# Moving the partial-sum adds of the seven-product MLP slots from the Vector engine into PSUM: bank assignment, copies, waits and counts

A Trainium2 kernel in raw Bass, reviewed for correctness before it was run.

## The reference

~~~python
import numpy as np
import jax
import jax.numpy as jnp
def _softmax(x, axis=-1):
    return jax.nn.softmax(x, axis=axis)
def _gelu(x):
    return jax.nn.gelu(x, approximate=True)
def _silu(x):
    return jax.nn.silu(x)
def _sigmoid(x):
    return jax.nn.sigmoid(x)
def _layernorm(x, axis=-1, eps=1e-05):
    m = jnp.mean(x, axis=axis, keepdims=True)
    v = jnp.var(x, axis=axis, keepdims=True)
    return (x - m) / jnp.sqrt(v + eps)
def _scatter_add(tgt, idx, src, axis=0):
    return tgt.at[idx].add(src)
def _segment_sum(src, seg, n):
    return jax.ops.segment_sum(src, seg, n)
kernel_name = 'mk_cond_seq_d4_seqx_r4_7df1fe'
def setup_inputs(seed: int=0):
    np.random.seed(seed)
    _w = jnp.asarray
    def _rec_inputs():
        import jax
        import jax.numpy as jnp
        _rk = jax.random.key(seed)
        x = 0.5 + 0.2887 * jax.random.normal(jax.random.fold_in(_rk, 1), (4, 512, 512), jnp.float32)
        _lenS = 512 - jax.random.randint(jax.random.fold_in(_rk, 7), (4,), 0, max(1, 512 // 4) + 1, jnp.int32)
        _lenS2 = 512 - jax.random.randint(jax.random.fold_in(_rk, 8), (4,), 0, max(1, 512 // 4) + 1, jnp.int32)
        itok_B_17_1546 = jax.random.randint(jax.random.fold_in(_rk, 12), (4,), 17, 1547, jnp.int32)
        itok_B_1_2 = jax.random.randint(jax.random.fold_in(_rk, 13), (4,), 1, 3, jnp.int32)
        return (x, itok_B_17_1546, itok_B_1_2, _lenS)
    x, itok_B_17_1546, itok_B_1_2, _lenS = _rec_inputs()
    def _L0_cond_setup():
        import jax, jax.numpy as jnp
        import numpy as np
        B, T, V = (8, 128, 512)
        H = 4 * V
        key = jax.random.key(seed)
        ks = jax.random.split(key, 16)
        s = lambda n: 1.0 / np.sqrt(n)
        inp = {'x': jax.random.uniform(ks[0], (B, T, V), dtype=jnp.float32), 'lens': jax.random.randint(ks[1], (B,), 1, T, dtype=jnp.int64), 'target_codes': jax.random.randint(ks[2], (B,), 0, V, dtype=jnp.int64), 'Wq': jax.random.normal(ks[3], (V, V), jnp.float32) * s(V), 'Wk': jax.random.normal(ks[4], (V, V), jnp.float32) * s(V), 'Wv': jax.random.normal(ks[5], (V, V), jnp.float32) * s(V), 'Wp': jax.random.normal(ks[6], (V, V), jnp.float32) * s(V), 'bp': jnp.zeros((V,), jnp.float32), 'cW1': jax.random.normal(ks[7], (V, H), jnp.float32) * s(V), 'cb1': jnp.zeros((H,), jnp.float32), 'cW2': jax.random.normal(ks[8], (H, V), jnp.float32) * s(H), 'cb2': jnp.zeros((V,), jnp.float32), 'mW1': jax.random.normal(ks[9], (2 * V, H), jnp.float32) * s(2 * V), 'mb1': jnp.zeros((H,), jnp.float32), 'mW2': jax.random.normal(ks[10], (H, V), jnp.float32) * s(H), 'mb2': jnp.zeros((V,), jnp.float32)}
        return inp
    _L0_cond_all = _L0_cond_setup()
    _L0_cond_in = {k: v for k, v in _L0_cond_all.items() if k in ('Wq', 'Wk', 'Wv', 'Wp', 'bp', 'cW1', 'cb1', 'cW2', 'cb2', 'mW1', 'mb1', 'mW2', 'mb2')}
    del _L0_cond_all
    def _L1_cond_setup():
        import jax, jax.numpy as jnp
        import numpy as np
        H = 512
        K = 256
        R = 3
        B = 8
        S = 512
        LN_EPS = 1e-05
        key = jax.random.key(seed)
        ks = jax.random.split(key, 8)
        sd_d = 1.0 / np.sqrt(H)
        sd_u = 1.0 / np.sqrt(K)
        return {'role': jax.random.randint(ks[0], (B,), 0, R), 'hidden_states': jax.random.normal(ks[1], (B, S, H), dtype=jnp.float32), 'W_down': jax.random.uniform(ks[2], (R, H, K), jnp.float32, -sd_d, sd_d), 'b_down': jax.random.uniform(ks[3], (R, K), jnp.float32, -sd_d, sd_d), 'W_up': jax.random.uniform(ks[4], (R, K, H), jnp.float32, -sd_u, sd_u), 'b_up': jax.random.uniform(ks[5], (R, H), jnp.float32, -sd_u, sd_u), 'gamma': jnp.ones((R, H), jnp.float32), 'beta': jnp.zeros((R, H), jnp.float32)}
    _L1_cond_all = _L1_cond_setup()
    _L1_cond_in = {k: v for k, v in _L1_cond_all.items() if k in ('W_down', 'b_down', 'W_up', 'b_up', 'gamma', 'beta')}
    del _L1_cond_all
    def _L2_cond_setup():
        import jax, jax.numpy as jnp
        import numpy as np
        B, T, V = (8, 128, 512)
        H = 4 * V
        key = jax.random.key(seed)
        ks = jax.random.split(key, 16)
        s = lambda n: 1.0 / np.sqrt(n)
        inp = {'x': jax.random.uniform(ks[0], (B, T, V), dtype=jnp.float32), 'lens': jax.random.randint(ks[1], (B,), 1, T, dtype=jnp.int64), 'target_codes': jax.random.randint(ks[2], (B,), 0, V, dtype=jnp.int64), 'Wq': jax.random.normal(ks[3], (V, V), jnp.float32) * s(V), 'Wk': jax.random.normal(ks[4], (V, V), jnp.float32) * s(V), 'Wv': jax.random.normal(ks[5], (V, V), jnp.float32) * s(V), 'Wp': jax.random.normal(ks[6], (V, V), jnp.float32) * s(V), 'bp': jnp.zeros((V,), jnp.float32), 'cW1': jax.random.normal(ks[7], (V, H), jnp.float32) * s(V), 'cb1': jnp.zeros((H,), jnp.float32), 'cW2': jax.random.normal(ks[8], (H, V), jnp.float32) * s(H), 'cb2': jnp.zeros((V,), jnp.float32), 'mW1': jax.random.normal(ks[9], (2 * V, H), jnp.float32) * s(2 * V), 'mb1': jnp.zeros((H,), jnp.float32), 'mW2': jax.random.normal(ks[10], (H, V), jnp.float32) * s(H), 'mb2': jnp.zeros((V,), jnp.float32)}
        return inp
    _L2_cond_all = _L2_cond_setup()
    _L2_cond_in = {k: v for k, v in _L2_cond_all.items() if k in ('Wq', 'Wk', 'Wv', 'Wp', 'bp', 'cW1', 'cb1', 'cW2', 'cb2', 'mW1', 'mb1', 'mW2', 'mb2')}
    del _L2_cond_all
    def _L3_cond_setup():
        import jax, jax.numpy as jnp
        import numpy as np
        B, S, H = (8, 512, 512)
        BN = 256
        E = 3
        LN_EPS = 1e-05
        key = jax.random.key(seed)
        ks = jax.random.split(key, 8)
        stream = jax.random.randint(ks[0], (B,), 0, E, dtype=jnp.int32)
        hidden_states = jax.random.normal(ks[1], (B, S, H), dtype=jnp.float32)
        W_down = jax.random.normal(ks[2], (E, H, BN), dtype=jnp.float32) * 0.02
        b_down = jnp.zeros((E, BN), dtype=jnp.float32)
        W_up = jax.random.normal(ks[3], (E, BN, H), dtype=jnp.float32) * 0.02
        b_up = jnp.zeros((E, H), dtype=jnp.float32)
        ln_w = jnp.ones((E, H), dtype=jnp.float32)
        ln_b = jnp.zeros((E, H), dtype=jnp.float32)
        return {'stream': stream, 'hidden_states': hidden_states, 'W_down': W_down, 'b_down': b_down, 'W_up': W_up, 'b_up': b_up, 'ln_w': ln_w, 'ln_b': ln_b}
    _L3_cond_all = _L3_cond_setup()
    _L3_cond_in = {k: v for k, v in _L3_cond_all.items() if k in ('W_down', 'b_down', 'W_up', 'b_up', 'ln_w', 'ln_b')}
    del _L3_cond_all
    return {'x': x, 'itok_B_17_1546': itok_B_17_1546, 'itok_B_1_2': itok_B_1_2, '_lenS': _lenS, 'L0_cond_Wq': _L0_cond_in['Wq'], 'L0_cond_Wk': _L0_cond_in['Wk'], 'L0_cond_Wv': _L0_cond_in['Wv'], 'L0_cond_Wp': _L0_cond_in['Wp'], 'L0_cond_bp': _L0_cond_in['bp'], 'L0_cond_cW1': _L0_cond_in['cW1'], 'L0_cond_cb1': _L0_cond_in['cb1'], 'L0_cond_cW2': _L0_cond_in['cW2'], 'L0_cond_cb2': _L0_cond_in['cb2'], 'L0_cond_mW1': _L0_cond_in['mW1'], 'L0_cond_mb1': _L0_cond_in['mb1'], 'L0_cond_mW2': _L0_cond_in['mW2'], 'L0_cond_mb2': _L0_cond_in['mb2'], 'L1_cond_W_down': _L1_cond_in['W_down'], 'L1_cond_b_down': _L1_cond_in['b_down'], 'L1_cond_W_up': _L1_cond_in['W_up'], 'L1_cond_b_up': _L1_cond_in['b_up'], 'L1_cond_gamma': _L1_cond_in['gamma'], 'L1_cond_beta': _L1_cond_in['beta'], 'L2_cond_Wq': _L2_cond_in['Wq'], 'L2_cond_Wk': _L2_cond_in['Wk'], 'L2_cond_Wv': _L2_cond_in['Wv'], 'L2_cond_Wp': _L2_cond_in['Wp'], 'L2_cond_bp': _L2_cond_in['bp'], 'L2_cond_cW1': _L2_cond_in['cW1'], 'L2_cond_cb1': _L2_cond_in['cb1'], 'L2_cond_cW2': _L2_cond_in['cW2'], 'L2_cond_cb2': _L2_cond_in['cb2'], 'L2_cond_mW1': _L2_cond_in['mW1'], 'L2_cond_mb1': _L2_cond_in['mb1'], 'L2_cond_mW2': _L2_cond_in['mW2'], 'L2_cond_mb2': _L2_cond_in['mb2'], 'L3_cond_W_down': _L3_cond_in['W_down'], 'L3_cond_b_down': _L3_cond_in['b_down'], 'L3_cond_W_up': _L3_cond_in['W_up'], 'L3_cond_b_up': _L3_cond_in['b_up'], 'L3_cond_ln_w': _L3_cond_in['ln_w'], 'L3_cond_ln_b': _L3_cond_in['ln_b']}
def reference(x, itok_B_17_1546, itok_B_1_2, _lenS, L0_cond_Wq, L0_cond_Wk, L0_cond_Wv, L0_cond_Wp, L0_cond_bp, L0_cond_cW1, L0_cond_cb1, L0_cond_cW2, L0_cond_cb2, L0_cond_mW1, L0_cond_mb1, L0_cond_mW2, L0_cond_mb2, L1_cond_W_down, L1_cond_b_down, L1_cond_W_up, L1_cond_b_up, L1_cond_gamma, L1_cond_beta, L2_cond_Wq, L2_cond_Wk, L2_cond_Wv, L2_cond_Wp, L2_cond_bp, L2_cond_cW1, L2_cond_cb1, L2_cond_cW2, L2_cond_cb2, L2_cond_mW1, L2_cond_mb1, L2_cond_mW2, L2_cond_mb2, L3_cond_W_down, L3_cond_b_down, L3_cond_W_up, L3_cond_b_up, L3_cond_ln_w, L3_cond_ln_b):
    import jax
    import jax.numpy as jnp
    def _L0_cond_ref(x, lens, target_codes, Wq, Wk, Wv, Wp, bp, cW1, cb1, cW2, cb2, mW1, mb1, mW2, mb2):
        import jax, jax.numpy as jnp
        import numpy as np
        B, T, V = (8, 128, 512)
        H = 4 * V
        scale = V ** (-0.5)
        q = x @ Wq
        k = x @ Wk
        v = x @ Wv
        attn = jnp.einsum('btd,bTd->btT', q, k) * scale
        attn = jax.nn.softmax(attn, axis=-1)
        attn_out = jnp.einsum('btT,bTd->btd', attn, v) @ Wp + bp
        target_embed = jax.nn.one_hot(target_codes, V, dtype=x.dtype)[:, None, :]
        cms_out = jax.nn.gelu(attn_out @ cW1 + cb1, approximate=False) @ cW2 + cb2
        cms_out = cms_out + target_embed
        concat = jnp.concatenate([attn_out, cms_out], axis=-1)
        modifier = jax.nn.gelu(concat @ mW1 + mb1, approximate=False) @ mW2 + mb2
        out = jnp.clip(x + cms_out + modifier, 0.0, 1.0)
        return out
    def _L1_cond_ref(role, hidden_states, W_down, b_down, W_up, b_up, gamma, beta):
        import jax, jax.numpy as jnp
        import numpy as np
        H = 512
        K = 256
        R = 3
        B = 8
        S = 512
        LN_EPS = 1e-05
        h = jnp.einsum('bsh,bhk->bsk', hidden_states, W_down[role]) + b_down[role][:, None, :]
        h = jax.nn.gelu(h, approximate=False)
        u = jnp.einsum('bsk,bkh->bsh', h, W_up[role]) + b_up[role][:, None, :]
        y = hidden_states + u
        mean = jnp.mean(y, axis=-1, keepdims=True)
        var = jnp.mean(jnp.square(y - mean), axis=-1, keepdims=True)
        yn = (y - mean) * jax.lax.rsqrt(var + LN_EPS)
        return yn * gamma[role][:, None, :] + beta[role][:, None, :]
    def _L2_cond_ref(x, lens, target_codes, Wq, Wk, Wv, Wp, bp, cW1, cb1, cW2, cb2, mW1, mb1, mW2, mb2):
        import jax, jax.numpy as jnp
        import numpy as np
        B, T, V = (8, 128, 512)
        H = 4 * V
        scale = V ** (-0.5)
        q = x @ Wq
        k = x @ Wk
        v = x @ Wv
        attn = jnp.einsum('btd,bTd->btT', q, k) * scale
        attn = jax.nn.softmax(attn, axis=-1)
        attn_out = jnp.einsum('btT,bTd->btd', attn, v) @ Wp + bp
        target_embed = jax.nn.one_hot(target_codes, V, dtype=x.dtype)[:, None, :]
        cms_out = jax.nn.gelu(attn_out @ cW1 + cb1, approximate=False) @ cW2 + cb2
        cms_out = cms_out + target_embed
        concat = jnp.concatenate([attn_out, cms_out], axis=-1)
        modifier = jax.nn.gelu(concat @ mW1 + mb1, approximate=False) @ mW2 + mb2
        out = jnp.clip(x + cms_out + modifier, 0.0, 1.0)
        return out
    def _L3_cond_ref(stream, hidden_states, W_down, b_down, W_up, b_up, ln_w, ln_b):
        import jax, jax.numpy as jnp
        import numpy as np
        B, S, H = (8, 512, 512)
        BN = 256
        E = 3
        LN_EPS = 1e-05
        Wd = W_down[stream]
        bd = b_down[stream]
        Wu = W_up[stream]
        bu = b_up[stream]
        g = ln_w[stream]
        b = ln_b[stream]
        residual = hidden_states
        h = jnp.einsum('bsh,bhk->bsk', hidden_states, Wd) + bd[:, None, :]
        h = jax.nn.gelu(h, approximate=False)
        h = jnp.einsum('bsk,bkh->bsh', h, Wu) + bu[:, None, :]
        h = residual + h
        mean = jnp.mean(h, axis=-1, keepdims=True)
        var = jnp.mean(jnp.square(h - mean), axis=-1, keepdims=True)
        h = (h - mean) * jax.lax.rsqrt(var + LN_EPS)
        return h * g[:, None, :] + b[:, None, :]
    x = _L0_cond_ref(x, _lenS, itok_B_17_1546, L0_cond_Wq, L0_cond_Wk, L0_cond_Wv, L0_cond_Wp, L0_cond_bp, L0_cond_cW1, L0_cond_cb1, L0_cond_cW2, L0_cond_cb2, L0_cond_mW1, L0_cond_mb1, L0_cond_mW2, L0_cond_mb2)
    x = _L1_cond_ref(itok_B_1_2, x, L1_cond_W_down, L1_cond_b_down, L1_cond_W_up, L1_cond_b_up, L1_cond_gamma, L1_cond_beta)
    x = _L2_cond_ref(x, _lenS, itok_B_17_1546, L2_cond_Wq, L2_cond_Wk, L2_cond_Wv, L2_cond_Wp, L2_cond_bp, L2_cond_cW1, L2_cond_cb1, L2_cond_cW2, L2_cond_cb2, L2_cond_mW1, L2_cond_mb1, L2_cond_mW2, L2_cond_mb2)
    x = _L3_cond_ref(itok_B_1_2, x, L3_cond_W_down, L3_cond_b_down, L3_cond_W_up, L3_cond_b_up, L3_cond_ln_w, L3_cond_ln_b)
    return x
_drawn_inputs = setup_inputs
def setup_inputs(seed=0):
    import zlib
    import numpy as np
    out = dict(_drawn_inputs(seed))
    spreads = {'L0_cond_bp': (0.0, 0.1),
     'L0_cond_cb1': (0.0, 0.1),
     'L0_cond_cb2': (0.0, 0.1),
     'L0_cond_mb1': (0.0, 0.1),
     'L0_cond_mb2': (0.0, 0.1),
     'L1_cond_gamma': (1.0, 0.2),
     'L1_cond_beta': (0.0, 0.1),
     'L2_cond_bp': (0.0, 0.1),
     'L2_cond_cb1': (0.0, 0.1),
     'L2_cond_cb2': (0.0, 0.1),
     'L2_cond_mb1': (0.0, 0.1),
     'L2_cond_mb2': (0.0, 0.1),
     'L3_cond_b_down': (0.0, 0.1),
     'L3_cond_b_up': (0.0, 0.1),
     'L3_cond_ln_w': (1.0, 0.2),
     'L3_cond_ln_b': (0.0, 0.1)}
    factors = {'L0_cond_Wq': 8.0, 'L0_cond_Wk': 7.988}
    for name, (base, spread) in spreads.items():
        noise = np.random.default_rng([zlib.crc32(name.encode()), seed]).standard_normal(out[name].shape)
        drawn = base * np.exp(spread * noise) if base else spread * noise
        out[name] = jnp.asarray(drawn.astype(out[name].dtype))
    for name, factor in factors.items():
        out[name] = (out[name] * factor).astype(out[name].dtype)
    return out
~~~

## The kernel before

This version passed the check below.

Parts that the change does not touch are left out, as marked.

~~~python
from contextlib import ExitStack
import numpy as np
import concourse.bass as bass
from concourse import mybir
F32, F32R, I32 = mybir.dt.float32, mybir.dt.float32r, mybir.dt.int32
ACT, ALU, AX = mybir.ActivationFunctionType, mybir.AluOpType, mybir.AxisListType
P = 128
D = 512
T = 512
KT = D // P
HID = 2048
HC = 256
MC = HC // P
CH = HID // HC
BATCHES, GROUP, LAYERS, ROLES = 4, 2, 2, 3
ROUNDS = LAYERS * BATCHES // GROUP
EPS = 1e-5
SCALE = float(D) ** -0.5
PIECE = 1024
BLK = 256
STAGE_TILES = 19
BP, CB1, CB2, MB1, MB2 = 0, KT, KT + HID // P, 2 * KT + HID // P, 2 * KT + 2 * HID // P
NVEC = 3 * KT + 2 * HID // P
BD, BU, GA, BE = 0, MC, MC + KT, MC + 2 * KT
NAVEC = MC + 3 * KT
FOLDS = 2 * LAYERS
N_FOLD = 4 * FOLDS
SLOTS = 2 * CH
LASTS = (CH - 1, SLOTS - 1)
M_Y0, M_V0, M_S0, M_Y1, M_V1, M_T0, M_S1 = range(0, 28, KT)
M_O0, M_T1, M_O1 = (28, 29, 34, 35), 30, (36, 37, 38, 39)
M_ATT = 40
S_Y0, S_V0, S_Y1, S_V1, S_P0, S_P1 = range(0, 24, KT)
S_ATT = 24
Q1, Q5, Q6, Q2, Q7, Q4, Q3 = range(7)
PRODUCTS = 7
G1 = (Q1, Q5, Q6, Q2, Q7)
G2 = (Q4, Q3)
BANK = {Q1: 0, Q6: 0, Q7: 0, Q4: 0, Q5: 1, Q3: 1, Q2: 2}
FRESH = (Q1, Q5, Q2)
RING_A = {Q1: 0, Q2: 1, Q7: 2, Q5: 3, Q6: 4, Q4: 10, Q3: 11}
RING_C = {Q1: 5, Q2: 6, Q7: 7, Q5: 8, Q6: 9, Q4: 12, Q3: 13}
RING_D = 14
RING = 18
B11, B21, T1, B22, T2, T3, T4 = range(7)
HI_AT = {B11: 0, B21: 2, T1: 4, B22: 6, T2: 16, T3: 20, T4: 24}
LO_AT = {B11: 8, B21: 10, T1: 12, B22: 14, T2: 18, T3: 22, T4: 26}
OPERAND = {Q1: B11, Q5: T1, Q6: T2, Q2: B21, Q7: T3, Q4: T4, Q3: B22}
XTILES = 28
BUILT = {B11: 1, B21: 2, T1: 3, B22: 4, T2: 5, T3: 6, T4: 7}
BUILDS = 7
CMS_T = {T1: 2, T2: 3, T3: 4, T4: 5}
B12 = 7
ATT_BUILT = {B11: 1, B21: 2, B12: 4, T1: 5, B22: 7, T2: 8, T3: 9, T4: 10}
ATT_BUILDS = 10
ATT_T = {T1: 1, T3: 2, T2: 3, T4: 4}
T_STEPS = 5
PLAIN_PRODUCTS = 6
PLAIN_DONE = (1, 2, 5, 6)
BANK8 = {Q1: 0, Q5: 1, Q2: 2, Q6: 3, Q7: 4, Q4: 5, Q3: 6}
ORDER8 = ((Q1, Q5, Q2, Q6, Q7, Q4, Q3), (Q1, Q2, Q5, Q6, Q7, Q4, Q3))
C11_8, U2_8, C12A_8, U3_8, C22_8, C21_8, C12_8 = range(1, 8)
def counts(first, usual, eighth):
    before, total = [], 0
    for n in range(SLOTS):
        before.append(total)
        total += first if n == 0 else eighth if n == CH else usual
    return before, total
PROD_BEFORE, ROUND_PRODUCTS = counts(PLAIN_PRODUCTS, PRODUCTS, 2 * PRODUCTS)
SNAP_BEFORE, ROUND_SNAPS = counts(0, 3, 1)
COMB_BEFORE, ROUND_COMBS = counts(0, 3, 7)
SPLIT = ((0, 1, 2, 3), (0, 3, 1, 2))
def split_order(n):
    return SPLIT[n in LASTS]
def weight_stream():
    ops, pieces = [], []
    def plain(r, name, at):
        pieces.append(((r, name), at))
        ops.append((r, name))
    def up(r, n, group):
        if group == 0:
            pieces.append(((r, "A", n), n % 2 if n < CH else 0))
            if n >= CH:
                pieces.append(((r, "C", n), 1))
        for part in "A" if n < CH else "AC":
            ops.append((r, part, n, group))
    def down(r, n):
        pieces.append(((r, "D", n), 2))
        ops.append((r, "D", n))
    for r in range(ROUNDS):
        if r == 0:
            for name, at in (("A0", 1), ("A1", 2), ("U0", 0), ("U1", 1)):
# ... lines 93 to 113 left out
OPS, PIECES = weight_stream()
W_AT = {key: N_FOLD + n + 1 for n, key in enumerate(OPS)}
STAGE_OF = dict(PIECES)
LAST_OP = {}
for op_key in OPS:
    LAST_OP[op_key[:3]] = W_AT[op_key]
STAGE_NTH, STAGE_FREE = {}, {}
# ... lines 121 to 125 left out
UPS = [key for key, _ in PIECES if key[1] in ("A", "C")]
SUM_AT = {key: 3 * n for n, key in enumerate(UPS)}
PLAIN_RING = {"P": 5, "A0": 0, "A1": 4, "U0": 8, "U1": 14, "d0": 0, "d1": 4, "u0": 8, "u1": 14}
def build(nc, x_t, codes, roles, fold_w, cms_w, mod_w, ada_w, vecs, avecs, out):
    folded = nc.dram_tensor("folded", (FOLDS, 2, P, PIECE), F32, kind="Internal").ap()
    x_mid = nc.dram_tensor("x_mid", (2, P, GROUP, KT, T), F32, kind="Internal").ap()
    ctx = ExitStack()
    with ctx:
# ... lines 134 to 142 left out
        def sem(name):
            return ctx.enter_context(nc.semaphore(name))
# ... lines 145 to 152 left out
        snap_at = cursor[0]
        snap = place("snap", [P, 3, T])
        lsum = place("lsum", [P, GROUP, T], F32, at=snap_at)
        stage_at = cursor[0]
# ... lines 157 to 178 left out
        bank = [ctx.enter_context(nc.psum_tensor(f"bank{i}", [P, 512], F32)) for i in range(8)]
# ... lines 180 to 193 left out
        cms_t, cms_hi, cms_lo = (sem(n) for n in ("cms_t", "cms_hi", "cms_lo"))
        prod_done, down_done, snapped, combined, gelu_done, h_hi, h_lo, added = (
            sem(n) for n in ("prod_done", "down_done", "snapped", "combined", "gelu_done", "h_hi", "h_lo", "added"))
        res_added, z_ready, z_hi, z_lo = (sem(n) for n in ("res_added", "z_ready", "z_hi", "z_lo"))
# ... lines 198 to 221 left out
        FOLD_ORDER = (0, 2, 1, 3)
# ... lines 223 to 248 left out
        def down_at(r, n, b):
            return ((r * SLOTS + n) * GROUP + b) * KT + KT
        def prod_at(r, n, q):
            return r * ROUND_PRODUCTS + PROD_BEFORE[n] + q + 1
        def plain_at(r, tile):
            return r * ROUND_PRODUCTS + PLAIN_DONE[tile]
        def prod8_at(r, part, q):
            return r * ROUND_PRODUCTS + PROD_BEFORE[CH] + PRODUCTS * part + ORDER8[part].index(q) + 1
        def snap_at_(r, n, which):
            return r * ROUND_SNAPS + SNAP_BEFORE[n] + which + 1
        def comb_at(r, n, which):
            return r * ROUND_COMBS + COMB_BEFORE[n] + which + 1
        def comb8_at(r, which):
            return r * ROUND_COMBS + COMB_BEFORE[CH] + which
        def hidden_at(r, n, tile):
            return (r * SLOTS + n) * 4 + split_order(n).index(tile) + 1
        def gelu_at(r, n, tile):
            order = (0, 1, 2, 3) if n == 0 else (0, 3, 1, 2)
            return (r * SLOTS + n) * 4 + order.index(tile) + 1
        block = ctx.enter_context(nc.Block())
        @block.sync
        def _(sp):
            def load(key, src):
                at = STAGE_OF[key]
                dst = stage_down[:, :] if at == 2 else stage_up[at][:, 0:8, :].rearrange("p k n -> p (k n)")
                sp.wait_ge(w_lo, STAGE_FREE[key])
                sp.dma_start(dst, src).then_inc(stage_in[at], 16)
            def load_attend(r):
                layer = r // 2
# ... lines 278 to 299 left out
            def keep_x(r):
                to = x_mid[r] if r < 2 else out[r - 2]
                done = x_kept if r < 2 else out_done
                for n in range(GROUP * KT):
                    sp.wait_ge(x_final, r * GROUP * KT + n + 1)
                    sp.dma_start(to[:, n // KT, n % KT, :], xs[:, n // KT, n % KT, :]).then_inc(done, 16)
            for q in range(N_FOLD):
                if q >= 4:
# ... lines 308 to 311 left out
            for r in range(ROUNDS):
# ... lines 313 to 331 left out
                if r + 1 < ROUNDS:
                    sp.wait_ge(prod_done, prod_at(r, SLOTS - 1, Q3))
                    sp.dma_start(pc[:, :, :, :], x_t[1] if r == 0 else x_mid[r - 1]).then_inc(x_early, 16)
                    load_attend(r + 1)
# ... lines 336 to 338 left out
        def _(pool):
# ... lines 340 to 355 left out
            def sums(key):
# ... lines 357 to 360 left out
                pool.wait_ge(stage_in[STAGE_OF[key]], 16 * STAGE_NTH[key])
                pool.tensor_tensor(s3_s1, a11_a22, a21, ALU.add).then_inc(sums_ready, 1)
                pool.wait_ge(sums_ready, at + 1)
                pool.tensor_tensor(s[:, 16:19:2, :], s[:, 12:15:2, :], s[:, 0:3:2, :], ALU.add).then_inc(sums_ready, 1)
                pool.wait_ge(sums_ready, at + 2)
                pool.tensor_tensor(s[:, 9:12:2, :], s[:, 16:19:2, :], s[:, 4:7:2, :], ALU.add).then_inc(sums_ready, 1)
            def residual(r, batch):
                for n in range(KT * batch, KT * (batch + 1)):
# ... lines 369 to 374 left out
                    pool.wait_ge(added, added_at(r, CH - 1, b, k))
                    pool.tensor_tensor(xs[:, b, k, :], xs[:, b, k, :], pc[:, b, k, :], ALU.add).then_inc(res_added, 1)
            for r in range(ROUNDS):
                for n in range(1, SLOTS):
# ... lines 379 to 386 left out
        def _(pe):
# ... lines 388 to 436 left out
            def attend(r):
# ... lines 438 to 450 left out
                for m in range(KT):
                    if r == 0:
                        pe.wait_ge(fold_raw, 12 + KT)
                    elif m >= 2:
                        pe.wait_ge(centred, before * GROUP * KT + (m - 1) * KT)
                    project_v(0, m, bank[V0_BANKS[m]][:, :])
# ... lines 457 to 486 left out
                for m in range(KT):
                    pe.wait_ge(attn_f, e0 + m + 1)
                    attended(1, m, bank[4 + m][:, :], yp_hi, yp_lo,
                             (lambda k: pe.wait_ge(at_lo, s0 + S_P1 + k + 1)) if m == 0 else None)
            def operand(src, blocks, q):
                return [(ring[:, 0, blocks[q] * BLK + j * P:blocks[q] * BLK + (j + 1) * P],
                         ring[:, 1, blocks[q] * BLK + j * P:blocks[q] * BLK + (j + 1) * P],
                         src[:, HI_AT[OPERAND[q]] + j, :], src[:, LO_AT[OPERAND[q]] + j, :]) for j in range(2)]
            def product(r, n, q):
                parts = operand(xa, RING_A, q)
                if n >= CH:
                    parts += operand(vc, RING_C, q)
                def operand_ready(k):
                    if n == 1 and k == 0:
                        pe.wait_ge(attn_lo, r * ATT_BUILDS + ATT_BUILT[OPERAND[q]])
                    if n > CH and k == 2 and q in (G1[0], G2[0]):
                        pe.wait_ge(w_lo, W_AT[r, "C", n, int(q in G2)])
                tile(bank[BANK[q]][:, :], parts, prod_done, operand_ready, start=q in FRESH)
            def up_plain(r):
                def weights(m, k):
                    at = PLAIN_RING["P"] * BLK + (2 * k + m) * P
                    return ring[:, 0, at:at + P], ring[:, 1, at:at + P]
                pe.wait_ge(w_lo, W_AT[r, "P"])
                pe.wait_ge(attn_lo, r * ATT_BUILDS + ATT_BUILT[B21])
                for m in range(2):
                    tile(bank[m][:, :], [(*weights(m, 2 * half + j), xa[:, HI_AT[blk] + j, :], xa[:, LO_AT[blk] + j, :])
                                         for half, blk in enumerate((B11, B21)) for j in range(2)], prod_done)
                pe.wait_ge(attn_lo, r * ATT_BUILDS + ATT_BUILT[B12])
                for m in range(2):
                    tile(bank[2 + m][:, :], [(*weights(m, j), ph_hi[:, 2 + j, :], ph_lo[:, 2 + j, :]) for j in range(2)], prod_done)
                pe.wait_ge(attn_lo, r * ATT_BUILDS + ATT_BUILT[B22])
                for m in range(2):
                    tile(bank[2 + m][:, :], [(*weights(m, 2 + j), xa[:, HI_AT[B22] + j, :], xa[:, LO_AT[B22] + j, :])
                                             for j in range(2)], prod_done, start=False)
            def up_parted(r):
                n = CH
                pe.wait_ge(w_lo, W_AT[r, "A", n, 1])
                pe.wait_ge(gelu_done, gelu_at(r, n - 1, 1))
                for q in ORDER8[0]:
                    if q == Q5:
                        pe.wait_ge(combined, comb_at(r, n - 1, 2))
                    if BANK8[q] >= 4:
                        pe.wait_ge(added, added_at(r, n - 1, 1, BANK8[q] - 4))
                    tile(bank[BANK8[q]][:, :], operand(xa, RING_A, q), prod_done)
                pe.wait_ge(w_lo, W_AT[r, "C", n, 1])
                for q in ORDER8[1]:
                    pe.wait_ge(cms_lo, r * BUILDS + BUILT[OPERAND[q]])
                    tile(bank[BANK8[q]][:, :], operand(vc, RING_C, q), prod_done, start=False)
            def up_first(r, n):
                pe.wait_ge(w_lo, W_AT[r, "A", n, 0])
                if n == 1:
                    pe.wait_ge(gelu_done, gelu_at(r, 0, 0))
                elif n == CH + 1:
                    pe.wait_ge(snapped, snap_at_(r, CH, 0))
                else:
                    pe.wait_ge(gelu_done, gelu_at(r, n - 1, 1))
                product(r, n, Q1)
                if n == 1:
                    pe.wait_ge(gelu_done, gelu_at(r, 0, 1))
                elif n == CH + 1:
                    pe.wait_ge(combined, comb8_at(r, C22_8))
                else:
                    pe.wait_ge(combined, comb_at(r, n - 1, 2))
                product(r, n, Q5)
                pe.wait_ge(snapped, snap_at_(r, n, 0))
                product(r, n, Q6)
                if n == 1:
                    pe.wait_ge(gelu_done, gelu_at(r, 0, 2))
                product(r, n, Q2)
                pe.wait_ge(snapped, snap_at_(r, n, 1))
                product(r, n, Q7)
            def up_second(r, n):
                pe.wait_ge(w_lo, W_AT[r, "A", n, 1])
                pe.wait_ge(snapped, snap_at_(r, n, 2))
                product(r, n, Q4)
                pe.wait_ge(combined, comb_at(r, n, 1))
                product(r, n, Q3)
            def down(r, n, b):
                if b == 0:
                    pe.wait_ge(w_lo, W_AT[r, "D", n])
                else:
                    pe.wait_ge(h_lo, hidden_at(r, n, 2))
                    pe.wait_ge(h_lo, hidden_at(r, n, 3))
                if n == CH and b == 0:
                    pe.wait_ge(combined, comb8_at(r, C12_8))
                for m in range(KT):
                    if n or b:
                        pe.wait_ge(added, added_at(r, n, b, m) - KT)
                    tile(bank[4 + m][:, :],
                         [(ring[:, 0, (RING_D * BLK + k * D + m * P):(RING_D * BLK + k * D + (m + 1) * P)],
                           ring[:, 1, (RING_D * BLK + k * D + m * P):(RING_D * BLK + k * D + (m + 1) * P)],
                           ph_hi[:, MC * b + k, :], ph_lo[:, MC * b + k, :]) for k in range(MC)],
                         down_done,
                         (lambda k: pe.wait_ge(h_lo, hidden_at(r, n, k))) if b == 0 and m == 0 else None)
            def mlp(r):
                for n in range(SLOTS):
                    if n == 0:
# ... lines 584 to 645 left out
        def _(act):
            def split_hi(key):
# ... lines 648 to 650 left out
                else:
                    act.wait_ge(stage_in[STAGE_OF[piece]], 16 * STAGE_NTH[piece])
                act.activation(ring_part(key, 0), staged(key), ACT.Copy).then_inc(w_hi, 1)
            def up_hi(r, n, group):
                for part in "A" if n < CH else "AC":
                    split_hi((r, part, n, group))
            def plain_hi(at, src, dst):
                for m in range(KT):
                    act.wait_ge(att_done, at + m + 1)
                    act.activation(dst(m), src(m), ACT.Copy).then_inc(at_hi, 1)
            def exps(r, b, banks):
                for m in range(KT):
# ... lines 663 to 666 left out
            def x_split(r, b):
                src = xs if r == 0 else pc
                if r:
                    act.wait_ge(x_early, 16 * r)
                for k in range(0, KT, 2):
                    act.activation(xa[:, 4 * b + k:4 * b + k + 2, :], src[:, b, k:k + 2, :], ACT.Copy).then_inc(x_hi, 1)
            def operand_hi(t, blk, src, done, j=0, n=2):
                act.activation(block_hi(t, blk, j, n), src, ACT.Copy).then_inc(done, 1)
            V0_BANKS = (6, 7, 4, 5)
            def attend(r):
# ... lines 677 to 710 left out
                for k in range(2):
                    attn(1, k)
                    act.wait_ge(attn_f, f0 + KT + k + 1)
                    act.activation(ph_hi[:, 2 + k, :], pc[:, 1, k, :], ACT.Copy).then_inc(attn_hi, 1)
                act.wait_ge(attn_t, t0 + ATT_T[T1])
                operand_hi(xa, T1, pc[:, 0, 0:2, :], attn_hi)
# ... lines 717 to 721 left out
            def slot0(r):
                t0 = r * len(ATT_T)
                def turn(tile):
                    act.wait_ge(prod_done, plain_at(r, tile))
                    act.activation(raw[:, tile, :], bank[tile][:, :], ACT.Gelu, bias=hidden_bias(r, 0, tile % 2)).then_inc(gelu_done, 1)
                turn(0)
                hidden_hi(r, 0, 0)
# ... lines 729 to 737 left out
            def slot8(r):
                n = CH
                act.wait_ge(prod_done, prod8_at(r, 1, Q1))
                act.activation(snap[:, 0, :], bank[BANK8[Q1]][:, :], ACT.Copy).then_inc(snapped, 1)
                split_hi((r, "A", n + 1, 0))
                act.wait_ge(combined, comb8_at(r, C11_8))
                gelu(r, n, 0, raw[:, 0, :])
                hidden_hi(r, n, 0)
                act.wait_ge(prod_done, prod8_at(r, 1, Q7))
                split_hi((r, "C", n + 1, 0))
                split_hi((r, "A", n + 1, 1))
                act.wait_ge(combined, comb8_at(r, C22_8))
                gelu(r, n, 3, raw[:, 3, :])
                act.wait_ge(combined, comb8_at(r, C21_8))
                gelu(r, n, 1, raw[:, 1, :])
                hidden_hi(r, n, 1)
                act.wait_ge(combined, comb8_at(r, C12_8))
                gelu(r, n, 2, raw[:, 2, :])
                split_hi((r, "C", n + 1, 1))
            def cms_build(r):
                t0 = r * T_STEPS
                act.wait_ge(added, added_at(r, CH - 1, 0, 3))
                operand_hi(vc, B11, pc[:, 0, 0:2, :], cms_hi)
                operand_hi(vc, B21, pc[:, 0, 2:4, :], cms_hi)
                act.wait_ge(cms_t, t0 + CMS_T[T1])
                operand_hi(vc, T1, raw[:, 0:2, :], cms_hi)
                act.wait_ge(added, added_at(r, CH - 1, 1, 3))
                operand_hi(vc, B22, pc[:, 1, 2:4, :], cms_hi)
                act.wait_ge(cms_t, t0 + CMS_T[T2])
                operand_hi(vc, T2, raw[:, 2:4, :], cms_hi)
                act.wait_ge(cms_t, t0 + CMS_T[T3])
                act.wait_ge(res_added, r * GROUP * KT + KT)
                operand_hi(vc, T3, raw[:, 0:2, :], cms_hi)
                act.wait_ge(cms_t, t0 + CMS_T[T4])
                act.wait_ge(res_added, r * GROUP * KT + 2 * KT)
                act.wait_ge(cms_lo, r * BUILDS + BUILT[B22])
                operand_hi(vc, T4, raw[:, 2:4, :], cms_hi)
            def take(r, n, which, q):
                act.wait_ge(prod_done, prod_at(r, n, q))
                act.activation(snap[:, which, :], bank[0][:, :], ACT.Copy).then_inc(snapped, 1)
            def hidden_bias(r, n, m):
                at = CB1 + MC * n + m if n < CH else MB1 + MC * (n - CH) + m
                return vec[:, r // 2, at:at + 1]
            def gelu(r, n, tile, src):
                act.activation(raw[:, tile, :], src, ACT.Gelu, bias=hidden_bias(r, n, tile % 2),
                               scale=-1.0 if tile % 2 else 1.0).then_inc(gelu_done, 1)
            def hidden_hi(r, n, tile):
                act.wait_ge(gelu_done, gelu_at(r, n, tile))
                act.activation(ph_hi[:, tile, :], raw[:, tile, :], ACT.Copy).then_inc(h_hi, 1)
            def slot(r, n):
                first, last = n in (0, CH), n in LASTS
                if not first:
                    if n - 1 not in (0, CH):
                        act.wait_ge(down_done, down_at(r, n - 2, 1))
                    hidden_hi(r, n - 1, 2)
                    hidden_hi(r, n - 1, 3)
                take(r, n, 0, Q1)
                if not first:
                    split_hi((r, "D", n - 1))
                take(r, n, 1, Q6)
                act.wait_ge(combined, comb_at(r, n, 0))
                gelu(r, n, 0, raw[:, 0, :])
                take(r, n, 2, Q7)
                if n + 1 < SLOTS:
                    up_hi(r, n + 1, 0)
                else:
                    split_hi((r, "d0"))
                    split_hi((r, "d1"))
                act.wait_ge(combined, comb_at(r, n, 1))
                gelu(r, n, 3, raw[:, 3, :])
                if not first:
                    act.wait_ge(down_done, down_at(r, n - 1, 0))
                hidden_hi(r, n, 0)
                if last:
                    act.wait_ge(down_done, down_at(r, n - 1, 1))
                    hidden_hi(r, n, 3)
                    split_hi((r, "D", n))
                act.wait_ge(prod_done, prod_at(r, n, Q4))
                gelu(r, n, 1, bank[0][:, :])
                hidden_hi(r, n, 1)
                act.wait_ge(combined, comb_at(r, n, 2))
                gelu(r, n, 2, raw[:, 2, :])
                if last:
                    hidden_hi(r, n, 2)
                act.wait_ge(prod_done, prod_at(r, n, Q3))
                if n + 1 < SLOTS:
                    up_hi(r, n + 1, 1)
                else:
                    split_hi((r, "u0"))
            def adapt(r):
                z0 = r * GROUP * KT
                for b in range(GROUP):
                    for k in range(KT):
                        act.wait_ge(z_ready, z0 + KT * b + k + 1)
                        act.activation(half_hi(vc, b, k), xs[:, b, k, :], ACT.Copy).then_inc(z_hi, 1)
                act.wait_ge(down_done, down_at(r, SLOTS - 1, 1))
                split_hi((r, "u1"))
                for j in range(GROUP * MC):
                    act.wait_ge(ada_done, r * 12 + j + 1)
                    row = 2 * r + j // MC
                    act.activation(raw[:, j, :], bank[j][:, :], ACT.Gelu,
                                   bias=avec[:, row, BD + j % MC:BD + j % MC + 1]).then_inc(ada_raw, 1)
                    act.wait_ge(ada_raw, r * GROUP * MC + j + 1)
                    act.activation(ph_hi[:, j, :], raw[:, j, :], ACT.Copy).then_inc(ada_hi, 1)
                if r + 1 < ROUNDS:
                    x_split(r + 1, 0)
# ... lines 844 to 847 left out
            def norm_sums(r, what):
                for b in range(GROUP):
                    act.wait_ge(sum_step, r * 12 + 6 * what + 3 * b + 3)
                    act.activation(ls_hi(b), lsum[:, b, :], ACT.Copy).then_inc(ls_hi_ready, 1)
            def norm_squares(r):
                for n in range(GROUP * KT):
                    act.wait_ge(centred, r * GROUP * KT + n + 1)
                    if n % KT >= 2:
                        act.wait_ge(sum_step, r * 12 + 6 + 3 * (n // KT) + n % KT - 1)
                    elif n >= KT:
                        act.wait_ge(sum_step, r * 12 + 6 + 3)
                    act.activation(raw[:, n % 2, :], xs[:, n // KT, n % KT, :], ACT.Square).then_inc(squared, 1)
# ... lines 860 to 863 left out
            def fold_hi(f):
                if f >= 2:
                    act.wait_ge(fold_done, KT * (f - 1))
                for n, q in enumerate(FOLD_ORDER):
                    act.wait_ge(fold_in[n], 16 * (f + 1))
                    act.activation(fold_piece(f, q)[0], fold_stage(n), ACT.Copy).then_inc(w_hi, 1)
            def fold_copy(f):
                if f >= 2:
                    act.wait_ge(fold_out[f % 2], 16)
                for m in range(KT):
                    act.wait_ge(fold_done, KT * f + m + 1)
                    act.activation(pc[:, f % 2, m, :], bank[4 * (f % 2) + m][:, :], ACT.Copy).then_inc(fold_raw, 1)
                act.wait_ge(fold_raw, KT * (f + 1))
                act.dma_start(folded[f].rearrange("q p n -> p q n"),
# ... lines 878 to 918 left out
        def _(dve):
# ... lines 920 to 922 left out
            def up_lo(r, n, group):
                for part in "A" if n < CH else "AC":
                    split_lo((r, part, n, group))
            def plain_lo(at, src, hi, lo):
                for m in range(KT):
                    dve.wait_ge(at_hi, at + m + 1)
                    dve.tensor_tensor(lo(m), src(m), f32(hi(m)), ALU.subtract).then_inc(at_lo, 1)
            def softmax(r, b, m_at, banks):
                e0 = r * GROUP * KT
# ... lines 932 to 947 left out
            def x_split(r, b):
                src = xs if r == 0 else pc
                for h, k in enumerate(range(0, KT, 2)):
                    dve.wait_ge(x_hi, 4 * r + 2 * b + h + 1)
                    dve.tensor_tensor(xa[:, 8 + 4 * b + k:8 + 4 * b + k + 2, :], src[:, b, k:k + 2, :],
                                      f32(xa[:, 4 * b + k:4 * b + k + 2, :]), ALU.subtract).then_inc(x_lo, 1)
            def operand_lo(t, blk, src, hi_sem, at, lo_sem, j=0, n=2):
                dve.wait_ge(hi_sem, at)
                dve.tensor_tensor(block_lo(t, blk, j, n), src, f32(block_hi(t, blk, j, n)), ALU.subtract).then_inc(lo_sem, 1)
            def t_one(j, f_sem, f_at, t_sem):
                dve.wait_ge(f_sem, f_at)
# ... lines 959 to 1017 left out
            def slot8(r):
                n = CH
                def combine8(which, q, to, other):
                    dve.wait_ge(prod_done, prod8_at(r, 1, q))
                    dve.tensor_tensor(to, bank[BANK8[q]][:, :], other, ALU.add).then_inc(combined, 1)
                split_lo((r, "A", n + 1, 0))
                dve.wait_ge(cms_lo, (r + 1) * BUILDS)
                dve.wait_ge(snapped, snap_at_(r, n, 0))
                combine8(C11_8, Q2, raw[:, 0, :], snap[:, 0, :])
                combine8(U2_8, Q6, snap[:, 1, :], snap[:, 0, :])
                dve.wait_ge(combined, comb8_at(r, U2_8))
                combine8(C12A_8, Q5, raw[:, 2, :], snap[:, 1, :])
                combine8(U3_8, Q7, snap[:, 2, :], snap[:, 1, :])
                dve.wait_ge(combined, comb8_at(r, U3_8))
                combine8(C22_8, Q5, raw[:, 3, :], snap[:, 2, :])
                hidden_lo(r, n, 0)
                split_lo((r, "C", n + 1, 0))
                combine8(C21_8, Q4, raw[:, 1, :], snap[:, 2, :])
                combine8(C12_8, Q3, raw[:, 2, :], raw[:, 2, :])
                split_lo((r, "A", n + 1, 1))
                hidden_lo(r, n, 1)
                split_lo((r, "C", n + 1, 1))
            def down_add(r, n, b, m):
                dve.wait_ge(down_done, down_at(r, n, b) - KT + m + 1)
                src = bank[4 + m][:, :]
                if n == 0:
                    row = 2 * r + b
                    dve.wait_ge(attn_lo, (r + 1) * ATT_BUILDS)
                    done = dve.tensor_scalar(pc[:, b, m, :], src, cbias[:, row, m:m + 1], None, ALU.add)
                elif n < CH:
                    dve.wait_ge(added, added_at(r, n - 1, b, m))
                    done = dve.tensor_tensor(pc[:, b, m, :], src, pc[:, b, m, :], ALU.add)
                elif n == CH:
                    dve.wait_ge(res_added, r * GROUP * KT + KT * b + m + 1)
                    done = dve.scalar_tensor_tensor(xs[:, b, m, :], src, vec[:, r // 2, MB2 + m:MB2 + m + 1],
                                                    xs[:, b, m, :], ALU.add, ALU.add)
                else:
                    dve.wait_ge(added, added_at(r, n - 1, b, m))
                    done = dve.tensor_tensor(xs[:, b, m, :], src, xs[:, b, m, :], ALU.add)
                done.then_inc(added, 1)
            def combine(r, n, which):
                dve.wait_ge(snapped, snap_at_(r, n, (0, 2, 1)[which]))
                if which == 0:
                    dve.wait_ge(prod_done, prod_at(r, n, Q2))
                    src, s, to = bank[2], 0, 0
                elif which == 1:
                    src, s, to = bank[1], 2, 3
                else:
                    dve.wait_ge(prod_done, prod_at(r, n, Q3))
                    src, s, to = bank[1], 1, 2
                dve.tensor_tensor(raw[:, to, :], src[:, :], snap[:, s, :], ALU.add).then_inc(combined, 1)
            def hidden_lo(r, n, tile):
                dve.wait_ge(h_hi, hidden_at(r, n, tile))
                dve.tensor_tensor(ph_lo[:, tile, :], raw[:, tile, :], f32(ph_hi[:, tile, :]), ALU.subtract).then_inc(h_lo, 1)
            def slot(r, n):
                first, last = n in (0, CH), n in LASTS
                if not first:
                    hidden_lo(r, n - 1, 2)
                    hidden_lo(r, n - 1, 3)
                    split_lo((r, "D", n - 1))
                combine(r, n, 0)
                combine(r, n, 1)
                if not first:
                    down_add(r, n - 1, 0, 0)
                if n + 1 < SLOTS:
                    up_lo(r, n + 1, 0)
                else:
                    split_lo((r, "d0"))
                    split_lo((r, "d1"))
                if not first:
                    for m in range(1, KT):
                        down_add(r, n - 1, 0, m)
                hidden_lo(r, n, 0)
                if last:
                    for m in range(KT):
                        down_add(r, n - 1, 1, m)
                    hidden_lo(r, n, 3)
                    split_lo((r, "D", n))
                    hidden_lo(r, n, 1)
                    combine(r, n, 2)
                    hidden_lo(r, n, 2)
                else:
                    combine(r, n, 2)
                    hidden_lo(r, n, 1)
                    if not first:
                        down_add(r, n - 1, 1, 0)
                if n + 1 < SLOTS:
                    up_lo(r, n + 1, 1)
                else:
                    split_lo((r, "u0"))
                if not last and not first:
                    for m in range(1, KT):
                        down_add(r, n - 1, 1, m)
            def cms_end(r):
                t0, step0, n = r * BUILDS, r * T_STEPS, CH - 1
                for m in range(KT):
                    down_add(r, n, 0, m)
                operand_lo(vc, B11, pc[:, 0, 0:2, :], cms_hi, t0 + 1, cms_lo)
                operand_lo(vc, B21, pc[:, 0, 2:4, :], cms_hi, t0 + 2, cms_lo)
                for j in range(2):
                    down_add(r, n, 1, j)
                    t_one(j, added, added_at(r, n, 1, j), cms_t)
                for j in range(2):
                    down_add(r, n, 1, 2 + j)
# ... lines 1122 to 1148 left out
            def adapt(r, more):
# ... lines 1150 to 1157 left out
                for b in range(GROUP):
                    for k in range(KT):
                        dve.wait_ge(ada_done, r * 12 + 4 + KT * b + k + 1)
                        dve.scalar_tensor_tensor(xs[:, b, k, :], bank[(4 if b == 0 else 0) + k][:, :],
                                                 avec[:, 2 * r + b, BU + k:BU + k + 1], xs[:, b, k, :],
                                                 ALU.add, ALU.add).then_inc(ada_added, 1)
                        if not more and (b, k) == (1, 1):
                            norm_centre(r, 0, 1)
                    if more and b == 0:
                        split_lo((r + 1, "U0"))
            def norm_sum3(r, what, b, terms, ready):
                at = r * 12 + 6 * what + 3 * b
                for n in range(3):
# ... lines 1171 to 1174 left out
                    dve.tensor_tensor(lsum[:, b, :], lsum[:, b, :] if n else terms(0), terms(n + 1),
                                      ALU.add).then_inc(sum_step, 1)
            def norm_lo(r, what):
                for b in range(GROUP):
# ... lines 1179 to 1201 left out
            def norm_affine(r, b):
                row = 2 * r + b
                for k in range(KT):
                    dve.wait_ge(scaled, r * GROUP * KT + KT * b + k + 1)
                    dve.tensor_scalar(xs[:, b, k, :], xs[:, b, k, :], avec[:, row, GA + k:GA + k + 1],
                                      avec[:, row, BE + k:BE + k + 1], ALU.mult, ALU.add).then_inc(x_final, 1)
            def fold_lo(f):
                for n, q in enumerate(FOLD_ORDER):
# ... lines 1210 to 1226 left out
            for layer in range(LAYERS):
                for n in range(BATCHES):
                    dve.tensor_tensor(cbias[:, BATCHES * layer + n, :], hot[:, n, :], vec[:, layer, CB2:CB2 + KT],
                                      ALU.add).then_inc(cbias_ready, 1)
            dve.wait_ge(avec_in, 16 * LAYERS * BATCHES)
            dve.wait_ge(cbias_ready, LAYERS * BATCHES)
# ... lines 1233 to 1255 left out
def kernel(**inputs):
# ... lines 1257 to 1286 left out
    args = [nc.dram_tensor(k, v.shape, mybir.dt.from_np(v.dtype), kind="ExternalInput").ap() for k, v in arrays.items()]
    out = nc.dram_tensor("out", (2, P, GROUP, KT, T), F32, kind="ExternalOutput").ap()
# ... lines 1289 to 1292 left out
~~~

## The change

In the ordinary slots of the MLP, the change lets the tensor engine do more of the final additions. The Scalar engine copies P1 into bank 2 and U2 = P1+P6 into bank 3, and Q2 and Q3 then accumulate onto those copies. P5 alone is kept in SBUF, so the Vector engine does two adds per slot (C22 and C12) instead of three, and the gelu of tile 0 reads its PSUM bank directly. Waits and semaphore counts are renumbered to match.

~~~diff
--- before.py
+++ after.py
@@ -35,10 +35,12 @@
 Q1, Q5, Q6, Q2, Q7, Q4, Q3 = range(7)
 PRODUCTS = 7
 G1 = (Q1, Q5, Q6, Q2, Q7)
 G2 = (Q4, Q3)
-BANK = {Q1: 0, Q6: 0, Q7: 0, Q4: 0, Q5: 1, Q3: 1, Q2: 2}
-FRESH = (Q1, Q5, Q2)
+BANK = {Q1: 0, Q6: 0, Q7: 0, Q4: 0, Q5: 1, Q2: 2, Q3: 3}
+FRESH = (Q1, Q5)
+COPY_P1, COPY_P5, COPY_U2 = range(3)
+C22, C12 = range(2)
 RING_A = {Q1: 0, Q2: 1, Q7: 2, Q5: 3, Q6: 4, Q4: 10, Q3: 11}
 RING_C = {Q1: 5, Q2: 6, Q7: 7, Q5: 8, Q6: 9, Q4: 12, Q3: 13}
 RING_D = 14
 RING = 18
@@ -67,9 +69,9 @@
         total += first if n == 0 else eighth if n == CH else usual
     return before, total
 PROD_BEFORE, ROUND_PRODUCTS = counts(PLAIN_PRODUCTS, PRODUCTS, 2 * PRODUCTS)
 SNAP_BEFORE, ROUND_SNAPS = counts(0, 3, 1)
-COMB_BEFORE, ROUND_COMBS = counts(0, 3, 7)
+COMB_BEFORE, ROUND_COMBS = counts(0, 2, 7)
 SPLIT = ((0, 1, 2, 3), (0, 3, 1, 2))
 def split_order(n):
     return SPLIT[n in LASTS]
 def weight_stream():
@@ -523,9 +525,11 @@
                 pe.wait_ge(w_lo, W_AT[r, "A", n, 1])
                 pe.wait_ge(gelu_done, gelu_at(r, n - 1, 1))
                 for q in ORDER8[0]:
                     if q == Q5:
-                        pe.wait_ge(combined, comb_at(r, n - 1, 2))
+                        pe.wait_ge(snapped, snap_at_(r, n - 1, COPY_P5))
+                    if q == Q6:
+                        pe.wait_ge(combined, comb_at(r, n - 1, C12))
                     if BANK8[q] >= 4:
                         pe.wait_ge(added, added_at(r, n - 1, 1, BANK8[q] - 4))
                     tile(bank[BANK8[q]][:, :], operand(xa, RING_A, q), prod_done)
                 pe.wait_ge(w_lo, W_AT[r, "C", n, 1])
@@ -545,22 +549,19 @@
                     pe.wait_ge(gelu_done, gelu_at(r, 0, 1))
                 elif n == CH + 1:
                     pe.wait_ge(combined, comb8_at(r, C22_8))
                 else:
-                    pe.wait_ge(combined, comb_at(r, n - 1, 2))
+                    pe.wait_ge(snapped, snap_at_(r, n - 1, COPY_P5))
                 product(r, n, Q5)
-                pe.wait_ge(snapped, snap_at_(r, n, 0))
+                pe.wait_ge(snapped, snap_at_(r, n, COPY_P1))
                 product(r, n, Q6)
-                if n == 1:
-                    pe.wait_ge(gelu_done, gelu_at(r, 0, 2))
                 product(r, n, Q2)
-                pe.wait_ge(snapped, snap_at_(r, n, 1))
+                pe.wait_ge(snapped, snap_at_(r, n, COPY_U2))
                 product(r, n, Q7)
             def up_second(r, n):
                 pe.wait_ge(w_lo, W_AT[r, "A", n, 1])
-                pe.wait_ge(snapped, snap_at_(r, n, 2))
+                pe.wait_ge(combined, comb_at(r, n, C22))
                 product(r, n, Q4)
-                pe.wait_ge(combined, comb_at(r, n, 1))
                 product(r, n, Q3)
             def down(r, n, b):
                 if b == 0:
                     pe.wait_ge(w_lo, W_AT[r, "D", n])
@@ -771,11 +772,11 @@
                 act.wait_ge(cms_t, t0 + CMS_T[T4])
                 act.wait_ge(res_added, r * GROUP * KT + 2 * KT)
                 act.wait_ge(cms_lo, r * BUILDS + BUILT[B22])
                 operand_hi(vc, T4, raw[:, 2:4, :], cms_hi)
-            def take(r, n, which, q):
+            def take(r, n, q, to):
                 act.wait_ge(prod_done, prod_at(r, n, q))
-                act.activation(snap[:, which, :], bank[0][:, :], ACT.Copy).then_inc(snapped, 1)
+                act.activation(to, bank[BANK[q]][:, :], ACT.Copy).then_inc(snapped, 1)
             def hidden_bias(r, n, m):
                 at = CB1 + MC * n + m if n < CH else MB1 + MC * (n - CH) + m
                 return vec[:, r // 2, at:at + 1]
             def gelu(r, n, tile, src):
@@ -790,21 +791,23 @@
                     if n - 1 not in (0, CH):
                         act.wait_ge(down_done, down_at(r, n - 2, 1))
                     hidden_hi(r, n - 1, 2)
                     hidden_hi(r, n - 1, 3)
-                take(r, n, 0, Q1)
+                take(r, n, Q1, bank[BANK[Q2]][:, :])
                 if not first:
                     split_hi((r, "D", n - 1))
-                take(r, n, 1, Q6)
-                act.wait_ge(combined, comb_at(r, n, 0))
-                gelu(r, n, 0, raw[:, 0, :])
-                take(r, n, 2, Q7)
+                take(r, n, Q5, snap[:, 0, :])
+                take(r, n, Q6, bank[BANK[Q3]][:, :])
+                act.wait_ge(prod_done, prod_at(r, n, Q2))
+                act.wait_ge(h_lo, hidden_at(r, n - 1, 0))
+                gelu(r, n, 0, bank[BANK[Q2]][:, :])
+                act.wait_ge(prod_done, prod_at(r, n, Q7))
                 if n + 1 < SLOTS:
                     up_hi(r, n + 1, 0)
                 else:
                     split_hi((r, "d0"))
                     split_hi((r, "d1"))
-                act.wait_ge(combined, comb_at(r, n, 1))
+                act.wait_ge(combined, comb_at(r, n, C22))
                 gelu(r, n, 3, raw[:, 3, :])
                 if not first:
                     act.wait_ge(down_done, down_at(r, n - 1, 0))
                 hidden_hi(r, n, 0)
@@ -814,9 +817,9 @@
                     split_hi((r, "D", n))
                 act.wait_ge(prod_done, prod_at(r, n, Q4))
                 gelu(r, n, 1, bank[0][:, :])
                 hidden_hi(r, n, 1)
-                act.wait_ge(combined, comb_at(r, n, 2))
+                act.wait_ge(combined, comb_at(r, n, C12))
                 gelu(r, n, 2, raw[:, 2, :])
                 if last:
                     hidden_hi(r, n, 2)
                 act.wait_ge(prod_done, prod_at(r, n, Q3))
@@ -1055,18 +1058,12 @@
                     dve.wait_ge(added, added_at(r, n - 1, b, m))
                     done = dve.tensor_tensor(xs[:, b, m, :], src, xs[:, b, m, :], ALU.add)
                 done.then_inc(added, 1)
             def combine(r, n, which):
-                dve.wait_ge(snapped, snap_at_(r, n, (0, 2, 1)[which]))
-                if which == 0:
-                    dve.wait_ge(prod_done, prod_at(r, n, Q2))
-                    src, s, to = bank[2], 0, 0
-                elif which == 1:
-                    src, s, to = bank[1], 2, 3
-                else:
-                    dve.wait_ge(prod_done, prod_at(r, n, Q3))
-                    src, s, to = bank[1], 1, 2
-                dve.tensor_tensor(raw[:, to, :], src[:, :], snap[:, s, :], ALU.add).then_inc(combined, 1)
+                q, to = (Q7, 3) if which == C22 else (Q3, 2)
+                dve.wait_ge(snapped, snap_at_(r, n, COPY_P5))
+                dve.wait_ge(prod_done, prod_at(r, n, q))
+                dve.tensor_tensor(raw[:, to, :], bank[BANK[q]][:, :], snap[:, 0, :], ALU.add).then_inc(combined, 1)
             def hidden_lo(r, n, tile):
                 dve.wait_ge(h_hi, hidden_at(r, n, tile))
                 dve.tensor_tensor(ph_lo[:, tile, :], raw[:, tile, :], f32(ph_hi[:, tile, :]), ALU.subtract).then_inc(h_lo, 1)
             def slot(r, n):
@@ -1074,10 +1071,9 @@
                 if not first:
                     hidden_lo(r, n - 1, 2)
                     hidden_lo(r, n - 1, 3)
                     split_lo((r, "D", n - 1))
-                combine(r, n, 0)
-                combine(r, n, 1)
+                combine(r, n, C22)
                 if not first:
                     down_add(r, n - 1, 0, 0)
                 if n + 1 < SLOTS:
                     up_lo(r, n + 1, 0)
@@ -1093,12 +1089,12 @@
                         down_add(r, n - 1, 1, m)
                     hidden_lo(r, n, 3)
                     split_lo((r, "D", n))
                     hidden_lo(r, n, 1)
-                    combine(r, n, 2)
+                    combine(r, n, C12)
                     hidden_lo(r, n, 2)
                 else:
-                    combine(r, n, 2)
+                    combine(r, n, C12)
                     hidden_lo(r, n, 1)
                     if not first:
                         down_add(r, n - 1, 1, 0)
                 if n + 1 < SLOTS:
~~~

## The check

The check is the build for the chip, then a run in the instruction-level simulator with its race detector on. The run must end, and the outputs must be finite and agree with the reference within bounds. The ways it can end:

A. it passes
B. a data race: two accesses to the same memory (SBUF, PSUM or DRAM) that nothing orders, a PSUM bank conflict among them
C. a semaphore race: a wait that different increments can meet, or an increment or clear that is not ordered with a wait and can change what the wait sees
D. deadlock or hang: instructions wait on each other for ever, whether the build finds the cycle, the simulator stops, or the run times out
E. NaN or inf turns up in an output or on the way
F. wrong values: finite, but they differ from the reference by more than the check allows
G. a read of memory that was never written or still holds another tile's data, or an access out of bounds
H. the build refuses the kernel: no space, an operand or instruction that the hardware rules do not allow, or a check of the builder such as low-precision accumulation
I. the chip stops the program with an error

## The review, before the run

**Accumulating onto copied data (most consequential).** `FRESH = (Q1, Q5)` makes Q2 and Q3 run with `start=False` on data that ScalarE wrote. The Trainium skill's PSUM page says ScalarE writes neither set nor clear the written-bits, so the bits of banks 2 and 3 must already be set.
- Before slot 1, `up_plain` writes `bank[2 + m]` for m = 0, 1 with a fresh start, over 128 partitions and 512 columns.
- Before slot 9, `up_parted` writes banks 0 to 6 fresh, with Q2 in bank 2 and Q6 in bank 3.
- Between those points PE writes the two banks only with Q2 and Q3, and `down` uses banks 4 to 7. The bits stay set, so both products add.

**Bank 2.**
- The P1 copy follows ACT's own earlier read. That is `gelu(n-1, 0)` for most slots, and slot 0's tile 2 for n = 1, where `hidden_hi(r, 0, 2)` waits on its gelu.
- For n = 9 the reader is DVE's C11_8, which ACT has waited for.
- PE waits on COPY_P1 before Q6, hence before Q2. ACT waits for Q2 before gelu 0.
- The dropped n == 1 wait on gelu (0,2) is covered through that copy.

**Bank 3.**
- The U2 copy follows ACT's wait on `comb_at(r, n-1, C12)`. For n = 1 it follows `hidden_hi(r, 0, 3)`, and for n = 9 the C22_8 wait, which is past U2_8.
- PE waits on COPY_U2 before Q7, hence before Q3. C12 waits for Q3.
- In slot 8, Q6 starts bank 3 afresh behind the new wait on C12 of slot 7.
- After slot 15 the adapter reuses bank 3. Its operands pass through DVE's z split, which follows C12 in DVE program order. The PE lines there are not shown.

**Banks 0 and 1.**
- DVE now reads bank 0 for C22 after Q7, and `up_second` waits for C22 before Q4.
- Q1 of the next slot waits for gelu tile 1.
- Bank 1 is read only by the P5 copy, and the next Q5 waits on COPY_P5. Slots 1 and 9 keep their own waits, and `up_parted` has the new one.
- No two engines meet in a bank: during the P1 copy (banks 0 and 2) PE is in bank 1, and during the U2 copy (banks 0 and 3) it is in bank 2.

**snap and raw.**
- `snap[:, 0, :]` is rewritten only after ACT waited for C12 of the previous slot, its last reader. In slot 9 the readers C11_8 and U2_8 precede C22_8.
- Tile 0's gelu now writes `raw[:, 0, :]` without DVE in between. The DVE reader is covered by `act.wait_ge(h_lo, hidden_at(r, n - 1, 0))`. Tile 0 is first in both split orders, so the count is right for n-1 = 0 and 8.
- raw 2 and 3 are written after `hidden_lo(n-1, 2)` and `hidden_lo(n-1, 3)` on DVE, which waited for ACT's reads.

**Counts.**
- Three `snapped` increments per ordinary slot, in the order P1, P5, U2, match indices 0, 1, 2.
- Two `combined` increments, C22 then C12, match `counts(0, 2, 7)`. A round is 14·2 + 7 = 35.
- All visible `comb_at` callers use the new names.

**Deadlock.** PE runs Q1, Q5, Q6, Q2, Q7 and needs only the copies of P1 and U2. ACT takes Q1, Q5, Q6, Q2, Q7 in that same order. DVE's C22 needs P5 and Q7, and Q4 needs C22. There is no cycle. The kept wait on Q7 before `up_hi(n + 1, 0)` still protects the ring.

**Algebra.** C11 = P1+P2 in bank 2. C22 = U3+P5. C12 = (U2+P3)+P5. C21 stays in bank 0. Signs and biases are unchanged, and only the fp32 order of addition moves.

**Legality.** ScalarE reads and writes PSUM in fp32, and each DVE add has one PSUM input.

**Least trust.** The PSUM seeding by ScalarE, and any unshown line that might still use an old combine index or bank 3.

Chances: A 86%, B 4%, C 1%, D 3%, E 1%, F 3%, G 1%, H 1%, I 0%.

Forecast: A

## The result

The version failed with a data race.

~~~text
RaceCondition: Single-core race (core 0)
WRITE(raw_54) without proper synchronization with prior op READ(raw_54) which is DVE instruction #116, but this WRITE is only synchronized with DVE instructions through #112.
Prior Instruction I-15916 : DVE TensorTensor wait:S[h_hi]>=4 out=[dt.float32r@ph_lo_53_set+1536:[[2048, 128], [1, 512]]] in=[dt.float32@raw_54_set+1536:[[2048, 128], [1, 512]], dt.float32@ph_hi_52_set+1536:[[2048, 128], [1, 512]]] op=AluOpType.subtract  update:S[h_lo]++1
Current Instruction I-15921 : DVE TensorTensor wait:S[prod_done]>=11 out=[dt.float32@raw_54_set+1536:[[2048, 128], [1, 512]]] in=[dt.float32@bank0_set:[[512, 128], [1, 512]], dt.float32@snap_55_set:[[1536, 128], [1, 512]]] op=AluOpType.add  update:S[combined]++1
~~~

## The repair

A later version passed the same check. Against the failing version:

~~~diff
--- before.py
+++ after.py
@@ -1056,18 +1056,19 @@
                                                     xs[:, b, m, :], ALU.add, ALU.add)
                 else:
                     dve.wait_ge(added, added_at(r, n - 1, b, m))
                     done = dve.tensor_tensor(xs[:, b, m, :], src, xs[:, b, m, :], ALU.add)
                 done.then_inc(added, 1)
             def combine(r, n, which):
                 q, to = (Q7, 3) if which == C22 else (Q3, 2)
                 dve.wait_ge(snapped, snap_at_(r, n, COPY_P5))
                 dve.wait_ge(prod_done, prod_at(r, n, q))
+                dve.wait_ge(h_lo, hidden_at(r, n - 1, to))
                 dve.tensor_tensor(raw[:, to, :], bank[BANK[q]][:, :], snap[:, 0, :], ALU.add).then_inc(combined, 1)
             def hidden_lo(r, n, tile):
                 dve.wait_ge(h_hi, hidden_at(r, n, tile))
                 dve.tensor_tensor(ph_lo[:, tile, :], raw[:, tile, :], f32(ph_hi[:, tile, :]), ALU.subtract).then_inc(h_lo, 1)
             def slot(r, n):
                 first, last = n in (0, CH), n in LASTS
                 if not first:
                     hidden_lo(r, n - 1, 2)
                     hidden_lo(r, n - 1, 3)
~~~

## Why

The message names two DVE instructions on the same bytes of `raw`. Offset 1536 in rows of 2048 is tile 3.

The prior read is the subtract of `hidden_lo`. Its wait `h_hi`>=4 is `hidden_at(0, 0, 3)` = 0 + index 3 + 1, so it is `hidden_lo(r, n - 1, 3)`, run in slot 1 of round 0. The later write adds `bank0` and `snap` into the same tile. Its wait `prod_done`>=11 is `prod_at(0, 1, Q7)` = 6 + 4 + 1, so it is `combine(r, n, C22)` in slot 1. This is a write after a read on one engine, and the checker does not accept program order as the ordering.

In the version before, the order came by a detour through ACT.
- DVE ran `hidden_lo(r, n - 1, 3)` and then `combine(r, n, 0)`, which raised `combined`.
- ACT waited for that with `act.wait_ge(combined, comb_at(r, n, 0))`, and only afterwards ran `take(r, n, 2, Q7)`, which raised `snapped`.
- `combine(r, n, 1)` waited for that copy before it wrote `raw[:, 3, :]`.

The chain DVE → ACT → DVE therefore carried the completion of a DVE instruction later than the read.

The change removes `combine(r, n, 0)`, and the new C22 waits only for `snap_at_(r, n, COPY_P5)` and `prod_done` of Q7. PE's Q7 waits for the U2 copy. On ACT, the P1, P5 and U2 copies all stand before `act.wait_ge(h_lo, hidden_at(r, n - 1, 0))`. That wait would in any case cover only tile 0. No visible line on this path waits for `hidden_lo(n-1, 3)`, so C22 is known to follow DVE only through an older instruction, #112 in the message. Which instruction #112 is cannot be read from the printed lines.

The repair adds `dve.wait_ge(h_lo, hidden_at(r, n - 1, to))` in `combine`. For C22, `to` is 3. `combine` is not used by slot 8, and the visible callers have n-1 outside `LASTS`, so the split order is (0, 1, 2, 3) and the wait asks for the fourth `h_lo` increment of slot n-1. That is the completion of exactly the read in the message. The increment comes from an earlier instruction in DVE's own order, so the wait cannot deadlock. It is a real ordering edge, so it cures the race in the program rather than hiding it from the check.

For C12 the same line asks for the third increment (tile 2) and appears redundant. `up_second` waits for `comb_at(r, n, C22)` before Q4 and Q3, and C12 waits for Q3. That is already a round trip from a DVE instruction later than `hidden_lo(n-1, 2)`. Putting the wait on C22 alone should then be enough (not run).

The run stopped at slot 1 of round 0. The visible lines give later ordinary slots the same gap. The bodies of `split_hi` and the order inside `mlp` are left out, so an incidental edge there is not excluded. The repaired version passed with the PSUM seeding, bank assignment and counts untouched, so none of those needed mending.

## On a chip

Nothing shown establishes harm on the chip. The Trainium skill's VectorE page measures stale data for a same-engine read after write with no semaphore, and says that one intervening DVE op removes it; it reports nothing for a write after a read like this one. In the code `split_lo((r, "D", n - 1))`, whose body is left out, stands between the two instructions on DVE's in-order queue, so harm looks unlikely but is not settled.

## The review in hindsight

The step that went wrong is: "raw 2 and 3 are written after `hidden_lo(n-1, 2)` and `hidden_lo(n-1, 3)` on DVE, which waited for ACT's reads." The clause about ACT holds. For DVE's own reads, though, program order was taken as synchronization without looking for a wait.

In several places the kept code does not rely on that, though the visible hazards there are reads after writes: `dve.wait_ge(combined, comb8_at(r, U2_8))` in `slot8`, `dve.wait_ge(added, added_at(r, n - 1, b, m))` in `down_add`, and `pool.wait_ge(sums_ready, at + 1)` are all waits of an engine on its own increments.

The review did notice for tile 0 that gelu writes "without DVE in between", and it found the replacement `h_lo` wait. It did not ask what else the removed `combine(r, n, 0)` and ACT's wait on it had ordered. Following `snapped` index 2 back through `act.wait_ge(combined, comb_at(r, n, 0))` would have shown that tile 3's protection went with it. The PSUM seeding, named as least trusted, was sound in the later passing run.

## What to carry to other kernels

When an instruction and its cross-engine wait are deleted, list every pair of accesses that the round trip was ordering, including pairs on one engine. Off PE, do not count program order on one engine as an ordering for a buffer that is rewritten: find the wait that carries the reader's completion back to the writer, or an explicit drain. Where the detour is gone, a wait of the engine on its own reader's increment can restore the edge, as the added `h_lo` wait did here.
